# Attention and FFN kernel: one shared pool of single-bank PSUM tiles, key halves split straight from PSUM, reordered first loads, explicit issue order for some DMAs, and new pacing of filler work

A Trainium2 kernel in Tile, reviewed for correctness before it was run.

## The reference

~~~python
import numpy as np
import jax
import jax.numpy as jnp
def _softmax(x, axis=-1):
    return jax.nn.softmax(x, axis=axis)
def _gelu(x):
    return jax.nn.gelu(x, approximate=True)
def _silu(x):
    return jax.nn.silu(x)
def _sigmoid(x):
    return jax.nn.sigmoid(x)
def _layernorm(x, axis=-1, eps=1e-05):
    m = jnp.mean(x, axis=axis, keepdims=True)
    v = jnp.var(x, axis=axis, keepdims=True)
    return (x - m) / jnp.sqrt(v + eps)
def _scatter_add(tgt, idx, src, axis=0):
    return tgt.at[idx].add(src)
def _segment_sum(src, seg, n):
    return jax.ops.segment_sum(src, seg, n)
kernel_name = 'mk_seq_postln_d1_jaxref_r4_c802eb'
def setup_inputs(seed: int=0):
    np.random.seed(seed)
    _w = jnp.asarray
    def _L0_attn_setup():
        import jax, jax.numpy as jnp
        import numpy as np
        import math
        D_MODEL = 512
        NUM_HEADS = 16
        HEAD_DIM = D_MODEL // NUM_HEADS
        key = jax.random.key(seed)
        k_x, k_wqkv, k_bqkv, k_wo, k_bo = jax.random.split(key, 5)
        B, S = (2, 512)
        scale = 1.0 / math.sqrt(D_MODEL)
        return {'x': jax.random.normal(k_x, (B, S, D_MODEL), dtype=jnp.float32), 'w_qkv': jax.random.normal(k_wqkv, (3 * D_MODEL, D_MODEL), dtype=jnp.float32) * scale, 'b_qkv': jax.random.normal(k_bqkv, (3 * D_MODEL,), dtype=jnp.float32) * 0.01, 'w_out': jax.random.normal(k_wo, (D_MODEL, D_MODEL), dtype=jnp.float32) * scale, 'b_out': jax.random.normal(k_bo, (D_MODEL,), dtype=jnp.float32) * 0.01}
    _L0_attn_in = _L0_attn_setup()
    def _L0_ffn_setup():
        import jax, jax.numpy as jnp
        import numpy as np
        @jax.custom_vjp
        def ste_sign(x):
            return jnp.sign(x)
        def _ste_fwd(x):
            return (jnp.sign(x), None)
        def _ste_bwd(_, g):
            return (g,)
        ste_sign.defvjp(_ste_fwd, _ste_bwd)
        D_MODEL = 512
        D_HIDDEN = 2048
        key = jax.random.key(seed)
        k_x, k_up, k_dn = jax.random.split(key, 3)
        x = jax.random.normal(k_x, (2, 512, D_MODEL), dtype=jnp.float32)
        up_weight = jax.random.normal(k_up, (D_HIDDEN, D_MODEL), dtype=jnp.float32) * 0.02
        down_weight = jax.random.normal(k_dn, (D_MODEL, D_HIDDEN), dtype=jnp.float32) * 0.02
        up_scale = jnp.ones((D_HIDDEN,), dtype=jnp.float32)
        down_scale = jnp.ones((D_MODEL,), dtype=jnp.float32)
        output_scale = jnp.ones((1,), dtype=jnp.float32)
        return {'x': x, 'up_weight': up_weight, 'down_weight': down_weight, 'up_scale': up_scale, 'down_scale': down_scale, 'output_scale': output_scale}
    _L0_ffn_in = _L0_ffn_setup()
    _d = {'L0_attn_x': _L0_attn_in['x'], 'L0_attn_w_qkv': _L0_attn_in['w_qkv'], 'L0_attn_b_qkv': _L0_attn_in['b_qkv'], 'L0_attn_w_out': _L0_attn_in['w_out'], 'L0_attn_b_out': _L0_attn_in['b_out'], 'L0_ffn_up_weight': _L0_ffn_in['up_weight'], 'L0_ffn_down_weight': _L0_ffn_in['down_weight'], 'L0_ffn_up_scale': _L0_ffn_in['up_scale'], 'L0_ffn_down_scale': _L0_ffn_in['down_scale'], 'L0_ffn_output_scale': _L0_ffn_in['output_scale']}
    _x0 = _d['L0_attn_x']
    _d['L0_attn_x'] = jax.random.normal(jax.random.fold_in(jax.random.key(seed), 1), (2, 1024, 512), dtype=_x0.dtype)
    del _x0
    return _d
def reference(L0_attn_x, L0_attn_w_qkv, L0_attn_b_qkv, L0_attn_w_out, L0_attn_b_out, L0_ffn_up_weight, L0_ffn_down_weight, L0_ffn_up_scale, L0_ffn_down_scale, L0_ffn_output_scale):
    def _L0_attn_ref(x, w_qkv, b_qkv, w_out, b_out):
        import jax, jax.numpy as jnp
        import numpy as np
        import math
        D_MODEL = 512
        NUM_HEADS = 16
        HEAD_DIM = D_MODEL // NUM_HEADS
        B, S, D = x.shape
        H, Hd = (NUM_HEADS, HEAD_DIM)
        qkv = jnp.einsum('bsd,ed->bse', x, w_qkv) + b_qkv
        qkv = qkv.reshape(B, S, 3, H, Hd)
        q = jnp.transpose(qkv[:, :, 0], (0, 2, 1, 3))
        k = jnp.transpose(qkv[:, :, 1], (0, 2, 1, 3))
        v = jnp.transpose(qkv[:, :, 2], (0, 2, 1, 3))
        scores = jnp.einsum('bhqd,bhkd->bhqk', q, k) / math.sqrt(Hd)
        causal = jnp.triu(jnp.full((S, S), -jnp.inf, dtype=scores.dtype), k=1)
        scores = scores + causal[None, None]
        attn = jax.nn.softmax(scores, axis=-1)
        out = jnp.einsum('bhqk,bhkd->bhqd', attn, v)
        out = jnp.transpose(out, (0, 2, 1, 3)).reshape(B, S, D)
        return jnp.einsum('bsd,ed->bse', out, w_out) + b_out
    def _L0_ffn_ref(x, up_weight, down_weight, up_scale, down_scale, output_scale):
        import jax, jax.numpy as jnp
        import numpy as np
        @jax.custom_vjp
        def ste_sign(x):
            return jnp.sign(x)
        def _ste_fwd(x):
            return (jnp.sign(x), None)
        def _ste_bwd(_, g):
            return (g,)
        ste_sign.defvjp(_ste_fwd, _ste_bwd)
        D_MODEL = 512
        D_HIDDEN = 2048
        up_w = ste_sign(up_weight)
        down_w = ste_sign(down_weight)
        hidden = jnp.einsum('bsd,hd->bsh', x, up_w) * up_scale
        hidden = jax.nn.relu(hidden)
        out = jnp.einsum('bsh,dh->bsd', hidden, down_w) * down_scale
        return out * output_scale
    x = L0_attn_x
    x = _layernorm(x + _L0_attn_ref(x, L0_attn_w_qkv, L0_attn_b_qkv, L0_attn_w_out, L0_attn_b_out), axis=-1)
    x = _layernorm(x + _L0_ffn_ref(x, L0_ffn_up_weight, L0_ffn_down_weight, L0_ffn_up_scale, L0_ffn_down_scale, L0_ffn_output_scale), axis=-1)
    return x
_drawn_inputs = setup_inputs
def setup_inputs(seed=0):
    import zlib
    import numpy as np
    out = dict(_drawn_inputs(seed))
    spreads = {'L0_ffn_up_scale': (1.0, 0.2), 'L0_ffn_down_scale': (1.0, 0.2)}
    factors = {'L0_attn_b_qkv': 6.112, 'L0_attn_b_out': 6.961}
    for name, (base, spread) in spreads.items():
        noise = np.random.default_rng([zlib.crc32(name.encode()), seed]).standard_normal(out[name].shape)
        drawn = base * np.exp(spread * noise) if base else spread * noise
        out[name] = jnp.asarray(drawn.astype(out[name].dtype))
    for name, factor in factors.items():
        out[name] = (out[name] * factor).astype(out[name].dtype)
    return out
~~~

## The kernel before

This version passed the check below.

~~~python
import math
from contextlib import ExitStack
import concourse.bass as bass
import concourse.tile as tile
from concourse import mybir
from concourse.bass import ts
from concourse.masks import make_identity
from concourse._compat import with_exitstack
F32 = mybir.dt.float32
F32R = mybir.dt.float32r
AF = mybir.ActivationFunctionType
ALU = mybir.AluOpType
AX = mybir.AxisListType
PSUM = bass.MemoryType.PSUM
PE = mybir.EngineType.PE
P = 128
EPS = 1e-5
HASTE = 400
MASKED = -3.0e38
@with_exitstack
def kernel_body(
    ctx: ExitStack,
    tc: tile.TileContext,
    x: bass.AP,
    xT: bass.AP,
    w_qkvT: bass.AP,
    b_qkvP: bass.AP,
    b_v: bass.AP,
    w_outT: bass.AP,
    b_out: bass.AP,
    up_wT: bass.AP,
    down_wT: bass.AP,
    up_scaleP: bass.AP,
    down_scale: bass.AP,
    output_scale: bass.AP,
    out: bass.AP,
    B: int,
    H: int,
):
    nc = tc.nc
    NT, D = x.shape
    F = up_wT.shape[1]
    S = NT // B
    HD = D // H
    NC = D // P
    HPC = P // HD
    NQ = S // P
    NFC = F // P
    TB = 512
    TPB = TB // P
    scale = 1.0 / math.sqrt(HD)
    NU = HPC
    const = ctx.enter_context(tc.tile_pool(name="const", bufs=1))
    ident = const.tile([P, P], F32, tag="ident", name="ident")
    make_identity(nc, ident)
    mask = const.tile([P, P], F32, tag="mask", name="mask")
    nc.gpsimd.memset(mask, 0.0)
    nc.gpsimd.affine_select(
        out=mask,
        in_=mask,
        compare_op=ALU.is_ge,
        fill=MASKED,
        base=0,
        pattern=[[-1, P]],
        channel_multiplier=1,
    )
    epst = const.tile([P, 1], F32, tag="eps", name="epst")
    nc.gpsimd.memset(epst, EPS)
    bqk = const.tile([P, b_qkvP.shape[1]], F32, tag="bqk", name="bqk")
    nc.gpsimd.dma_start(bqk, b_qkvP)
    ups = const.tile([P, NFC], F32, tag="ups", name="ups")
    nc.gpsimd.dma_start(ups, up_scaleP)
    osc = const.tile([P, 1], F32, tag="osc", name="osc")
    nc.gpsimd.dma_start(osc, output_scale.to_broadcast([P, 1]))
    bo = const.tile([P, D], F32, tag="bo", name="bo")
    nc.gpsimd.dma_start(bo, b_out.to_broadcast([P, D]))
    x1 = [const.tile([P, NQ, D], F32, tag=f"x1_{b}", name=f"x1_{b}") for b in range(B - 1)]
    p_sc = ctx.enter_context(tc.tile_pool(name="p_sc", bufs=2, space=PSUM))
    p_t = ctx.enter_context(tc.tile_pool(name="p_t", bufs=2, space=PSUM))
    p_o = ctx.enter_context(tc.tile_pool(name="p_o", bufs=1, space=PSUM))
    p_f = ctx.enter_context(tc.tile_pool(name="p_f", bufs=1, space=PSUM))
    bank = {"held": False}
    def hold(name):
        bank["held"] = True
        return p_f.tile([P, 4, P], F32, tag="f", name=name)
    def drop():
        bank["held"] = False
    up, down, raws = [], [], []
    NG = NFC // 4
    def fetch(src):
        w = raws[-1].tile([P, NC, TB], F32, tag="raw", name="raw")
        nc.sync.dma_start(w, src.rearrange("(c p) f -> p c f", p=P))
        return w
    def fetch_down(g, pool):
        down.append(pool.tile([P, 4, D], F32R, tag=f"dn{g}", name=f"dn{g}"))
        return fetch(down_wT[g * 4 * P : (g + 1) * 4 * P, :])
    xts = []
    def early():
        upp = ctx.enter_context(tc.tile_pool(name="up", bufs=1, side="right"))
        raws.append(ctx.enter_context(tc.tile_pool(name="raw", bufs=1, side="right")))
        xts.append(ctx.enter_context(tc.tile_pool(name="xt0", bufs=1, side="right")))
        for g in range(F // TB):
            up.append(upp.tile([P, NC, TB], F32R, tag=f"up{g}", name=f"up{g}"))
            w = fetch(up_wT[:, ts(g, TB)])
            yield
            nc.scalar.activation(up[g], w, AF.Sign)
    def turn(tb, parts):
        b, t0 = divmod(tb * TPB, NQ)
        hi = xts[tb % 2].tile([P, NC, TB], F32R, tag="x1H", name=f"x1H_{tb}")
        lo = xts[tb % 2].tile([P, NC, TB], F32R, tag="x1L", name=f"x1L_{tb}")
        for t in range(TPB):
            tp = hold(f"tpx_{tb}_{t}")
            for c in range(NC):
                nc.tensor.transpose(tp[:, c, :], x1[b][:, t0 + t, ts(c, P)], ident)
                if c < NC - 1:
                    yield 1
            nc.scalar.copy(hi[:, :, ts(t, P)], tp)
            nc.vector.tensor_tensor(
                lo[:, :, ts(t, P)], tp, hi[:, :, ts(t, P)].bitcast(F32), ALU.subtract
            )
            drop()
            yield 1
        parts[tb] = hi, lo
    with ExitStack() as c1:
        right = c1.enter_context(ExitStack())
        wp = right.enter_context(tc.tile_pool(name="wqkv", bufs=2, side="right"))
        hl = right.enter_context(tc.tile_pool(name="halves", bufs=1, side="right"))
        kqs = [
            right.enter_context(tc.tile_pool(name="stacks0", bufs=1, side="right")),
            c1.enter_context(tc.tile_pool(name="stacks1", bufs=1)),
        ]
        vp = c1.enter_context(tc.tile_pool(name="v", bufs=2))
        wop = c1.enter_context(tc.tile_pool(name="wout", bufs=1))
        pbuf = c1.enter_context(tc.tile_pool(name="probs", bufs=4))
        ptb = c1.enter_context(tc.tile_pool(name="probsT", bufs=8))
        sm = c1.enter_context(tc.tile_pool(name="small", bufs=6))
        rows = c1.enter_context(tc.tile_pool(name="rows", bufs=1))
        ap = c1.enter_context(tc.tile_pool(name="atT", bufs=1))
        load = {"DVE": 0.0, "ACT": 0.0}
        def evict(out, in_, n):
            cost = {"DVE": 60 + n / 0.96, "ACT": 170 + n / 1.2}
            e = min(load, key=lambda k: load[k] + cost[k])
            load[e] += cost[e]
            if e == "DVE":
                nc.vector.tensor_copy(out, in_)
            else:
                nc.scalar.copy(out, in_)
        inputs, weights, made, plain = {}, {}, {}, {}
        def load_x(b):
            t = const.tile([P, NC, S], F32, tag="xT", name=f"xT_{b}")
            for t0 in range(0, S, TB):
                for c in range(NC):
                    nc.sync.dma_start(
                        t[:, c, t0 : t0 + TB], xT[ts(c, P), b * S + t0 : b * S + t0 + TB]
                    )
            inputs[b] = t
        def load_w(b, e):
            w = wp.tile([P, NC, 3, P], F32, tag="w", name=f"w_{b}_{e}")
            for n in (1, 0, 2):
                nc.scalar.dma_start(
                    w[:, :, n, :],
                    w_qkvT[:, n * D + e * P : n * D + (e + 1) * P].rearrange(
                        "(c p) f -> p c f", p=P
                    ),
                )
            weights[b, e] = w
        def product(b, e, n, t0, full):
            xt, w = inputs[b], weights[b, e]
            ps = hold(f"ps_{b}_{e}_{n}_{t0}").rearrange("p a b -> p (a b)")
            for c in range(NC):
                nc.tensor.matmul(
                    ps,
                    lhsT=w[:, c, n, :],
                    rhs=xt[:, c, t0 : t0 + TB],
                    start=(c == 0),
                    stop=(c == NC - 1),
                )
                if c < NC - 1:
                    yield 4
            bias = bqk[:, n * NC + e : n * NC + e + 1]
            if n == 0:
                nc.vector.tensor_scalar(full, ps, bias, scale, ALU.add, ALU.mult)
            else:
                nc.scalar.activation(full, ps, AF.Identity, bias=bias)
            drop()
        def values_of(b, e, v, t0):
            xt, w = inputs[b], weights[b, e]
            ps = hold(f"ps_{b}_{e}_v_{t0}")
            for t in range(4):
                for c in range(NC):
                    nc.tensor.matmul(
                        ps[:, t, :],
                        lhsT=xt[:, c, t0 + t * P : t0 + (t + 1) * P],
                        rhs=w[:, c, 2, :],
                        start=(c == 0),
                        stop=(c == NC - 1),
                    )
                    if (t, c) != (3, NC - 1):
                        yield 1
            evict(v[:, t0 // P : t0 // P + 4, :], ps, 4 * P)
            drop()
        def split(hi, lo, t0, full):
            h = hi[:, t0 : t0 + TB]
            nc.gpsimd.tensor_copy(h, full)
            nc.gpsimd.tensor_tensor(lo[:, t0 : t0 + TB], full, h.bitcast(F32), ALU.subtract)
        def stack(st, n, hi, lo, t0):
            for g in range(4):
                half = (hi, lo)[g % 2 if n else g // 2]
                for u in range(NU):
                    nc.sync.dma_start(
                        st[ts(g, HD), u, t0:].bitcast(F32), half[ts(u, HD), t0:].bitcast(F32)
                    )
        def stacks(b, e):
            pool = kqs[(b * NC + e) % 2]
            return [
                pool.tile([P, NU, S], F32R, tag=f"st{n}", name=f"st_{b}_{e}_{n}") for n in range(2)
            ]
        def new_halves(b, e, n):
            return [
                hl.tile([P, S], F32R, tag=k, name=f"{k}_{b}_{e}_{n}") for k in ("hi", "lo")
            ]
        def new_full(b, e, n, t0):
            return hl.tile([P, TB], F32, tag="full", name=f"full_{b}_{e}_{n}_{t0}", bufs=2)
        def project(b, e):
            if e == 0:
                load_x(b)
            load_w(b, e)
            st = stacks(b, e)
            v = vp.tile([P, NQ, P], F32, tag="v", name=f"v_{b}_{e}")
            for n in (1, 0):
                hi, lo = new_halves(b, e, n)
                for t0 in range(0, S, TB):
                    full = new_full(b, e, n, t0)
                    yield from product(b, e, n, t0, full)
                    split(hi, lo, t0, full)
                    yield 4
                stack(st[n], n, hi, lo, 0)
            for t0 in range(0, S, TB):
                yield from values_of(b, e, v, t0)
                yield 1
            made[b, e] = (*st, v)
        def first_half():
            load_x(0)
            load_w(0, 0)
            v = vp.tile([P, NQ, P], F32, tag="v", name="v_0_0")
            kq = ptb.tile([P, 8, P], F32, tag="pt", name="kq")
            for n in (1, 0):
                full = kq[:, 4 * n : 4 * n + 4, :].rearrange("p a b -> p (a b)")
                yield from product(0, 0, n, 0, full)
                yield 4
            yield from values_of(0, 0, v, 0)
            yield 1
            plain[0, 0] = kq, v
        def second_half():
            kq, v = plain[0, 0]
            st = stacks(0, 0)
            hi, lo = new_halves(0, 0, 1)
            full = new_full(0, 0, 1, TB)
            yield from product(0, 0, 1, TB, full)
            split(hi, lo, 0, kq[:, 4:8, :].rearrange("p a b -> p (a b)"))
            split(hi, lo, TB, full)
            stack(st[1], 1, hi, lo, 0)
            yield 4
            full = new_full(0, 0, 0, TB)
            yield from product(0, 0, 0, TB, full)
            hi, lo = new_halves(0, 0, 0)
            split(hi, lo, TB, full)
            stack(st[0], 0, hi, lo, TB)
            yield 4
            yield from values_of(0, 0, v, TB)
            yield 1
            made[0, 0] = (*st, v)
        PROJECT = 2 * 2 * NC * 4 + NQ * NC
        wout = wop.tile([P, NC, D], F32, tag="wout", name="wout")
        class Unit:
            def __init__(self, b, e, i, heads):
                self.e, self.i, self.heads = e, i, heads
                self.n = f"{b}_{e}_{i}_{heads[0]}"
                self.N, self.W = (i + 1) * P, 2 * TB // len(heads)
                if (b, e) in made:
                    self.q4, self.k4, self.v = made[b, e]
                else:
                    self.kq, self.v = plain[b, e]
            def scores(self):
                i, N, W, n, G = self.i, self.N, self.W, self.n, len(self.heads)
                sc = p_sc.tile([P, 2 * TB], F32, tag="sc", name=f"sc_{n}")
                for j, u in enumerate(self.heads):
                    for k0 in range(0, N, TB):
                        k1 = min(k0 + TB, N)
                        if hasattr(self, "kq"):
                            q = self.kq[ts(u, HD), i, :]
                            k = self.kq[ts(u, HD), 4 : 5 + i, :].rearrange("p a b -> p (a b)")
                        else:
                            q, k = self.q4[:, u, ts(i, P)], self.k4[:, u, k0:k1]
                        nc.tensor.matmul(
                            sc[:, j * W + k0 : j * W + k1], lhsT=q, rhs=k, start=True, stop=True
                        )
                        if (j, k1) != (G - 1, N):
                            yield
                sc3 = sc.rearrange("p (g w) -> p g w", g=G)
                nc.vector.tensor_tensor(
                    sc3[:, :, ts(i, P)],
                    sc3[:, :, ts(i, P)],
                    mask[:, None, :].to_broadcast([P, G, P]),
                    ALU.add,
                )
                nm = sm.tile([P, G], F32, tag="nm", name=f"nm_{n}")
                nc.vector.tensor_reduce(nm, sc3[:, :, :N], AX.X, ALU.max, negate=True)
                pr = pbuf.tile([P, 2 * TB], F32, tag="pr", name=f"pr_{n}")
                sums = sm.tile([P, G], F32, tag="sums", name=f"sums_{n}")
                for j in range(G):
                    nc.scalar.activation(
                        pr[:, j * W : j * W + N],
                        sc[:, j * W : j * W + N],
                        AF.Exp,
                        bias=nm[:, j : j + 1],
                        accum_out=sums[:, j : j + 1],
                    )
                nc.vector.reciprocal(sums, sums)
                for j in range(G):
                    nc.gpsimd.tensor_scalar(
                        pr[:, j * W : j * W + N],
                        pr[:, j * W : j * W + N],
                        sums[:, j : j + 1],
                        1.0,
                        ALU.mult,
                        ALU.mult,
                    )
                self.pr = pr
                load["DVE"] += 400 + G * (P + N) / 0.96
                load["ACT"] += G * (390 + N / 1.2)
                yield
            def transposes(self):
                n, W = self.n, self.W
                blocks = [
                    j * W + k * P for j in range(len(self.heads)) for k in range(self.i + 1)
                ]
                pt = self.pt = ptb.tile([P, 8, P], F32, tag="pt", name=f"pt_{n}")
                for g in range(0, len(blocks), 4):
                    some = blocks[g : g + 4]
                    tp = p_t.tile([P, 4, P], F32, tag="tp", name=f"tp_{n}_{g}")
                    for k, at in enumerate(some):
                        nc.tensor.transpose(tp[:, k, :], self.pr[:, at : at + P], ident)
                        if k < len(some) - 1:
                            yield
                    m = len(some)
                    evict(pt[:, g : g + m, :], tp[:, :m, :], m * P)
                    yield
        class Step:
            def __init__(self, b, e, i, groups):
                self.b, self.e, self.i = b, e, i
                self.units = [Unit(b, e, i, g) for g in groups]
                assert [u for g in groups for u in g] == list(range(NU))
                self.cost = 128 * NU * (i + 1)
            def values(self):
                b, e, i = self.b, self.e, self.i
                if b not in atT:
                    while out_of_heads:
                        fill(1)
                    atT[b] = ap.tile([P, NC, S], F32, tag="atT", name=f"atT_{b}")
                to = p_o.tile([P, P], F32, tag="po", name=f"po_{b}_{e}_{i}")
                v = self.units[0].v
                each = [
                    (u, x.pt, j * (i + 1))
                    for x in self.units
                    for j, u in enumerate(x.heads)
                ][::-1]
                with tc.high_priority(offset=HASTE), tc.manual_schedule(engines={PE}):
                    for k in range(i, -1, -1):
                        for u, pt, at in each:
                            nc.tensor.matmul(
                                to[ts(u, HD), :],
                                lhsT=v[:, k, ts(u, HD)],
                                rhs=pt[:, at + k, :],
                                start=(k == i),
                                stop=(k == 0),
                            )
                nc.vector.tensor_scalar(
                    atT[b][:, e, ts(i, P)],
                    to,
                    bqk[:, 2 * NC + e : 2 * NC + e + 1],
                    None,
                    ALU.add,
                )
                if e == NC - 1:
                    out_of_heads.append(output(b, i))
        atT, out_of_heads, mv, done = {}, [], {}, {}
        def output(b, i):
            xb = rows.tile([P, D], F32, tag="xb", name=f"xb_{b}_{i}")
            nc.sync.dma_start(xb, x[ts(b * NQ + i, P), :])
            nc.gpsimd.tensor_tensor(xb, xb, bo, ALU.add)
            yield 4
            py = hold(f"py_{b}_{i}").rearrange("p a b -> p (a b)")
            for c in range(NC):
                nc.tensor.matmul(
                    py,
                    lhsT=atT[b][:, c, ts(i, P)],
                    rhs=wout[:, c, :],
                    start=(c == 0),
                    stop=(c == NC - 1),
                )
                if c < NC - 1:
                    yield 4
            if b == len(x1):
                x1.append(const.tile([P, NQ, D], F32, tag="xT", name=f"x1_{b}"))
            y = x1[b][:, i, :]
            nc.vector.tensor_tensor(y, py, xb, ALU.add)
            drop()
            st = sm.tile([P, 6], F32, tag="st", name=f"st_{b}_{i}")
            nc.vector.bn_stats(st, y)
            nc.vector.bn_aggr(mv[b][:, i, :], st)
            done[b] = done.get(b, 0) + 1
            if done[b] == NQ:
                m, yb = mv[b], x1[b]
                rs = sm.tile([P, NQ], F32, tag="rs", name=f"rs_{b}")
                nc.scalar.activation(rs, m[:, :, 1], AF.Sqrt, bias=epst)
                nc.vector.reciprocal(rs, rs)
                for t in range(NQ):
                    nc.vector.tensor_scalar(
                        yb[:, t, :],
                        yb[:, t, :],
                        m[:, t, 0:1],
                        rs[:, t : t + 1],
                        ALU.subtract,
                        ALU.mult,
                    )
            yield 4
        chunks = [(b, e) for b in range(B) for e in range(NC)]
        def grouped(i, most):
            g = min(most, 4 if i < 2 else 2 if i < 4 else 1)
            return [list(range(u, u + g)) for u in range(0, NU, g)]
        ALL = 128 * NU * NQ * (NQ + 1) / 2
        filler, owed = iter(()), 0.0
        current = None
        def fill(budget):
            nonlocal owed, current
            owed += budget
            while owed > 0:
                if current is None or not bank["held"]:
                    current = out_of_heads[0] if out_of_heads else filler
                got = next(current, None)
                if got is not None:
                    owed -= got
                elif current is filler:
                    owed = 0.0
                    return
                else:
                    out_of_heads.pop(0)
        def between(first, second, budget):
            a, z = list(first), list(second)
            n = max(len(a), len(z), 1)
            done = [0, 0]
            for k in range(n):
                for s, gens in enumerate((a, z)):
                    want = (k + 1) * len(gens) // n
                    while done[s] < want:
                        gens[done[s]]()
                        done[s] += 1
                fill(budget / n)
        def products(gen, n):
            return [lambda: next(gen)] * n
        def run(step, before, budget):
            n = max(len(step.units) if step else 0, len(before.units) if before else 0)
            for k in range(n):
                a, z = [], []
                if step and k < len(step.units):
                    u = step.units[k]
                    a = products(u.scores(), len(u.heads) * (1 if u.N <= TB else 2))
                if before and k < len(before.units):
                    u = before.units[k]
                    z = products(u.transposes(), len(u.heads) * (u.i + 1))
                between(a, z, budget / n)
        for got in first_half():
            pass
        late, parts = [], {}
        for at, (b, e) in enumerate(chunks):
            last = at + 1 == len(chunks)
            if e == 0:
                mv[b] = sm.tile([P, NQ, 2], F32, tag=f"mv{b}", name=f"mv_{b}", bufs=1)
            if last:
                right.close()
                signs = early()
                next(signs)
                filler = turn(0, parts)
            elif at:
                filler = project(*chunks[at + 1])
            tiles = range(NQ)
            for k, i in enumerate(tiles):
                if at == 0 and k == 0:
                    filler = second_half()
                elif at == 0 and k == NQ // 2:
                    while (b, e) not in made:
                        fill(1)
                    filler, owed = project(*chunks[at + 1]), 0.0
                    nc.sync.dma_start(wout, w_outT.rearrange("(c p) e -> p c e", p=P))
                if last and k:
                    next(signs, None)
                s = Step(b, e, i, grouped(i, 2 if (b, e) not in made else 4))
                if at:
                    share = 1.1 * PROJECT / ALL
                else:
                    share = (0.5 / 10 if k < NQ // 2 else 1.1 / 26) * PROJECT / (128 * NU)
                run(s, late[-1] if late else None, share * s.cost)
                if len(late) == 2:
                    late.pop(0).values()
                late.append(s)
            fill(2 * PROJECT)
            owed = 0.0
        run(None, late[-1], 0)
        for s in late:
            s.values()
        fill(2 * PROJECT)
    hp = ctx.enter_context(tc.tile_pool(name="hid", bufs=5))
    dnp = ctx.enter_context(tc.tile_pool(name="down", bufs=1))
    raws.append(ctx.enter_context(tc.tile_pool(name="raw2", bufs=2)))
    xts.append(ctx.enter_context(tc.tile_pool(name="xt1", bufs=1)))
    op = ctx.enter_context(tc.tile_pool(name="outs", bufs=3))
    sm2 = ctx.enter_context(tc.tile_pool(name="small2", bufs=4))
    dsc = op.tile([P, D], F32, tag="dsc", name="dsc", bufs=1)
    nc.gpsimd.dma_start(dsc, down_scale.to_broadcast([P, D]))
    coming = [fetch_down(g, dnp) for g in (0, 1)]
    for tb in range(NT // TB):
        final = tb + 1 == NT // TB
        b, t0 = divmod(tb * TPB, NQ)
        hi, lo = parts.pop(tb)
        banks = [p_sc.tile([P, 2 * TB], F32, tag="sc", name=f"pd_{tb}_{t}") for t in range(2)]
        pds = [banks[t // 2][:, ts(t % 2, D)] for t in range(TPB)]
        hids = {}
        behind = 4 if final else 2
        def second(f, t):
            for n, h in enumerate(hids[f]):
                nc.tensor.matmul(
                    pds[t],
                    lhsT=h[:, ts(t, P)],
                    rhs=down[f // 4][:, f % 4, :],
                    start=(f == 0 and n == 0),
                    stop=(f == NFC - 1 and n == 1),
                )
        order = ExitStack()
        if tb == 0:
            order.enter_context(tc.manual_schedule(engines={mybir.EngineType.Activation}))
        for f in range(NFC):
            pu = p_t.tile([P, 4, P], F32, tag="tp", name=f"pu_{tb}_{f}")
            pu = pu.rearrange("p a b -> p (a b)")
            for c in range(NC):
                for n, xp in enumerate((hi, lo)):
                    nc.tensor.matmul(
                        pu,
                        lhsT=up[f // TPB][:, c, ts(f % TPB, P)],
                        rhs=xp[:, c, :],
                        start=(c == 0 and n == 0),
                        stop=(c == NC - 1 and n == 1),
                    )
            hf = hp.tile([P, TB], F32, tag="hf", name=f"hf_{tb}_{f}", bufs=3)
            nc.scalar.activation(hf, pu, AF.Relu, scale=ups[:, f : f + 1])
            if tb == 0 and f % 4 == 0:
                g = f // 4
                nc.scalar.activation(down[g], coming[g], AF.Sign)
                if g + 2 < NG:
                    coming.append(fetch_down(g + 2, dnp))
            hh = hp.tile([P, TB], F32R, tag="hh", name=f"hh_{tb}_{f}")
            nc.vector.tensor_copy(hh, hf)
            hl = hp.tile([P, TB], F32R, tag="hl", name=f"hl_{tb}_{f}")
            nc.vector.tensor_tensor(hl, hf, hh.bitcast(F32), ALU.subtract)
            hids[f] = hh, hl
            if f >= behind:
                for t in range(TPB):
                    second(f - behind, t)
        order.close()
        if not final:
            for got in turn(tb + 1, parts):
                pass
        for t in range(TPB):
            for f in range(NFC - behind, NFC):
                second(f, t)
            y = op.tile([P, D], F32, tag="y", name=f"y_{tb}_{t}")
            nc.vector.scalar_tensor_tensor(y, pds[t], osc, dsc, ALU.mult, ALU.mult)
            adder = nc.vector if final and t + 1 == TPB else nc.gpsimd
            adder.tensor_tensor(y, y, x1[b][:, t0 + t, :], ALU.add)
            st = sm2.tile([P, 6], F32, tag="st", name=f"st2_{tb}_{t}")
            nc.vector.bn_stats(st, y)
            m = sm2.tile([P, 2], F32, tag="m", name=f"m2_{tb}_{t}")
            nc.vector.bn_aggr(m, st)
            rs = sm2.tile([P, 1], F32, tag="rs", name=f"rs2_{tb}_{t}")
            nc.scalar.activation(rs, m[:, 1:2], AF.Sqrt, bias=epst)
            nc.vector.reciprocal(rs, rs)
            nc.vector.tensor_scalar(y, y, m[:, 0:1], rs, ALU.subtract, ALU.mult)
            nc.sync.dma_start(out[ts(tb * TPB + t, P), :], y)
def kernel(
    L0_attn_x,
    L0_attn_w_qkv,
    L0_attn_b_qkv,
    L0_attn_w_out,
    L0_attn_b_out,
    L0_ffn_up_weight,
    L0_ffn_down_weight,
    L0_ffn_up_scale,
    L0_ffn_down_scale,
    L0_ffn_output_scale,
):
    import numpy as np
    import concourse.bacc as bacc
    from concourse.bass_utils import run_bass_kernel_spmd
    heads = 16
    x = np.asarray(L0_attn_x)
    B, S, D = x.shape
    x = x.reshape(B * S, D)
    b_qkv, up_scale = np.asarray(L0_attn_b_qkv), np.asarray(L0_ffn_up_scale)
    arrays = {
        "x": x,
        "xT": x.T,
        "w_qkvT": np.asarray(L0_attn_w_qkv).T,
        "b_qkvP": b_qkv.reshape(-1, P).T,
        "b_v": b_qkv[2 * D :].reshape(1, D),
        "w_outT": np.asarray(L0_attn_w_out).T,
        "b_out": np.asarray(L0_attn_b_out).reshape(1, D),
        "up_wT": np.asarray(L0_ffn_up_weight).T,
        "down_wT": np.asarray(L0_ffn_down_weight).T,
        "up_scaleP": up_scale.reshape(-1, P).T,
        "down_scale": np.asarray(L0_ffn_down_scale).reshape(1, D),
        "output_scale": np.asarray(L0_ffn_output_scale).reshape(1, 1),
    }
    arrays = {f"in_{k}": np.ascontiguousarray(a) for k, a in arrays.items()}
    nc = bacc.Bacc("TRN2", target_bir_lowering=False, num_devices=1)
    args = [
        nc.dram_tensor(k, a.shape, mybir.dt.from_np(a.dtype), kind="ExternalInput").ap()
        for k, a in arrays.items()
    ]
    args.append(nc.dram_tensor("out_0", x.shape, F32, kind="ExternalOutput").ap())
    with tile.TileContext(nc) as tc:
        kernel_body(tc, *args, B=B, H=heads)
    r = run_bass_kernel_spmd(nc, [arrays], core_ids=[0])
    return r.results[0]["out_0"].reshape(B, S, D)
~~~

## The change

The three small PSUM pools become one pool of four single-bank slots, so that transposes, value products, projections and FFN products can each use whichever bank is free. Keys are now split into their high and low F32R halves directly out of PSUM by ScalarE and VectorE, which takes that work off GpSimd. The first loads are reordered so that the first product starts earlier, and the residual and output-weight loads are queued behind more urgent work with `issue_after`. Projection work is spread unevenly over a chunk by `ahead`, and the next FFN block's transposes run inside the current block's loop.

~~~diff
--- before.py
+++ after.py
@@ -75,15 +75,15 @@
     bo = const.tile([P, D], F32, tag="bo", name="bo")
     nc.gpsimd.dma_start(bo, b_out.to_broadcast([P, D]))
     x1 = [const.tile([P, NQ, D], F32, tag=f"x1_{b}", name=f"x1_{b}") for b in range(B - 1)]
     p_sc = ctx.enter_context(tc.tile_pool(name="p_sc", bufs=2, space=PSUM))
-    p_t = ctx.enter_context(tc.tile_pool(name="p_t", bufs=2, space=PSUM))
-    p_o = ctx.enter_context(tc.tile_pool(name="p_o", bufs=1, space=PSUM))
-    p_f = ctx.enter_context(tc.tile_pool(name="p_f", bufs=1, space=PSUM))
+    p_s = ctx.enter_context(tc.tile_pool(name="p_s", bufs=4, space=PSUM))
+    def one_bank(name):
+        return p_s.tile([P, 4, P], F32, tag="s", name=name)
     bank = {"held": False}
     def hold(name):
         bank["held"] = True
-        return p_f.tile([P, 4, P], F32, tag="f", name=name)
+        return one_bank(name)
     def drop():
         bank["held"] = False
     up, down, raws = [], [], []
     NG = NFC // 4
@@ -144,28 +144,28 @@
             if e == "DVE":
                 nc.vector.tensor_copy(out, in_)
             else:
                 nc.scalar.copy(out, in_)
-        inputs, weights, made, plain = {}, {}, {}, {}
-        def load_x(b):
-            t = const.tile([P, NC, S], F32, tag="xT", name=f"xT_{b}")
-            for t0 in range(0, S, TB):
+        inputs, weights, made, plain, latest = {}, {}, {}, {}, {}
+        def load_x(b, blocks=range(0, S, TB)):
+            if b not in inputs:
+                inputs[b] = const.tile([P, NC, S], F32, tag="xT", name=f"xT_{b}")
+            for t0 in blocks:
                 for c in range(NC):
                     nc.sync.dma_start(
-                        t[:, c, t0 : t0 + TB], xT[ts(c, P), b * S + t0 : b * S + t0 + TB]
+                        inputs[b][:, c, t0 : t0 + TB], xT[ts(c, P), b * S + t0 : b * S + t0 + TB]
                     )
-            inputs[b] = t
-        def load_w(b, e):
-            w = wp.tile([P, NC, 3, P], F32, tag="w", name=f"w_{b}_{e}")
-            for n in (1, 0, 2):
-                nc.scalar.dma_start(
-                    w[:, :, n, :],
+        def load_w(b, e, queues):
+            if (b, e) not in weights:
+                weights[b, e] = wp.tile([P, NC, 3, P], F32, tag="w", name=f"w_{b}_{e}")
+            for n, queue in queues:
+                queue.dma_start(
+                    weights[b, e][:, :, n, :],
                     w_qkvT[:, n * D + e * P : n * D + (e + 1) * P].rearrange(
                         "(c p) f -> p c f", p=P
                     ),
                 )
-            weights[b, e] = w
-        def product(b, e, n, t0, full):
+        def product(b, e, n, t0):
             xt, w = inputs[b], weights[b, e]
             ps = hold(f"ps_{b}_{e}_{n}_{t0}").rearrange("p a b -> p (a b)")
             for c in range(NC):
                 nc.tensor.matmul(
@@ -176,14 +176,15 @@
                     stop=(c == NC - 1),
                 )
                 if c < NC - 1:
                     yield 4
+            return ps
+        def with_bias(b, e, n, full, ps):
             bias = bqk[:, n * NC + e : n * NC + e + 1]
             if n == 0:
                 nc.vector.tensor_scalar(full, ps, bias, scale, ALU.add, ALU.mult)
             else:
                 nc.scalar.activation(full, ps, AF.Identity, bias=bias)
-            drop()
         def values_of(b, e, v, t0):
             xt, w = inputs[b], weights[b, e]
             ps = hold(f"ps_{b}_{e}_v_{t0}")
             for t in range(4):
@@ -198,18 +199,21 @@
                     if (t, c) != (3, NC - 1):
                         yield 1
             evict(v[:, t0 // P : t0 // P + 4, :], ps, 4 * P)
             drop()
-        def split(hi, lo, t0, full):
-            h = hi[:, t0 : t0 + TB]
-            nc.gpsimd.tensor_copy(h, full)
-            nc.gpsimd.tensor_tensor(lo[:, t0 : t0 + TB], full, h.bitcast(F32), ALU.subtract)
-        def stack(st, n, hi, lo, t0):
+        def split(hi, lo, full):
+            nc.gpsimd.tensor_copy(hi, full)
+            nc.gpsimd.tensor_tensor(lo, full, hi.bitcast(F32), ALU.subtract)
+        def split_keys(b, e, hi, lo, ps):
+            bias = bqk[:, NC + e : NC + e + 1]
+            nc.scalar.activation(hi, ps, AF.Identity, bias=bias)
+            nc.vector.scalar_tensor_tensor(lo, ps, bias, hi.bitcast(F32), ALU.add, ALU.subtract)
+        def stack(st, n, hi, lo, to, at):
             for g in range(4):
                 half = (hi, lo)[g % 2 if n else g // 2]
                 for u in range(NU):
-                    nc.sync.dma_start(
-                        st[ts(g, HD), u, t0:].bitcast(F32), half[ts(u, HD), t0:].bitcast(F32)
+                    latest["SP"] = nc.sync.dma_start(
+                        st[ts(g, HD), u, to].bitcast(F32), half[ts(u, HD), at].bitcast(F32)
                     )
         def stacks(b, e):
             pool = kqs[(b * NC + e) % 2]
             return [
@@ -218,55 +222,67 @@
         def new_halves(b, e, n):
             return [
                 hl.tile([P, S], F32R, tag=k, name=f"{k}_{b}_{e}_{n}") for k in ("hi", "lo")
             ]
-        def new_full(b, e, n, t0):
-            return hl.tile([P, TB], F32, tag="full", name=f"full_{b}_{e}_{n}_{t0}", bufs=2)
         def project(b, e):
             if e == 0:
                 load_x(b)
-            load_w(b, e)
+            if (b, e) not in weights:
+                load_w(b, e, [(n, nc.scalar) for n in (1, 0, 2)])
             st = stacks(b, e)
             v = vp.tile([P, NQ, P], F32, tag="v", name=f"v_{b}_{e}")
             for n in (1, 0):
                 hi, lo = new_halves(b, e, n)
                 for t0 in range(0, S, TB):
-                    full = new_full(b, e, n, t0)
-                    yield from product(b, e, n, t0, full)
-                    split(hi, lo, t0, full)
+                    ps = yield from product(b, e, n, t0)
+                    block = slice(t0, t0 + TB)
+                    if n:
+                        split_keys(b, e, hi[:, block], lo[:, block], ps)
+                    else:
+                        full = hl.tile([P, TB], F32, tag="full", name=f"full_{b}_{e}_{t0}", bufs=2)
+                        with_bias(b, e, n, full, ps)
+                        split(hi[:, block], lo[:, block], full)
+                    drop()
                     yield 4
-                stack(st[n], n, hi, lo, 0)
+                stack(st[n], n, hi, lo, slice(0, S), slice(0, S))
             for t0 in range(0, S, TB):
                 yield from values_of(b, e, v, t0)
                 yield 1
             made[b, e] = (*st, v)
         def first_half():
-            load_x(0)
-            load_w(0, 0)
+            load_w(0, 0, [(1, nc.scalar)])
+            load_x(0, [0])
+            load_w(0, 0, [(0, nc.sync), (2, nc.sync)])
+            load_x(0, [TB])
             v = vp.tile([P, NQ, P], F32, tag="v", name="v_0_0")
             kq = ptb.tile([P, 8, P], F32, tag="pt", name="kq")
             for n in (1, 0):
-                full = kq[:, 4 * n : 4 * n + 4, :].rearrange("p a b -> p (a b)")
-                yield from product(0, 0, n, 0, full)
+                ps = yield from product(0, 0, n, 0)
+                with_bias(0, 0, n, kq[:, 4 * n : 4 * n + 4, :].rearrange("p a b -> p (a b)"), ps)
+                drop()
                 yield 4
             yield from values_of(0, 0, v, 0)
             yield 1
             plain[0, 0] = kq, v
         def second_half():
             kq, v = plain[0, 0]
             st = stacks(0, 0)
             hi, lo = new_halves(0, 0, 1)
-            full = new_full(0, 0, 1, TB)
-            yield from product(0, 0, 1, TB, full)
-            split(hi, lo, 0, kq[:, 4:8, :].rearrange("p a b -> p (a b)"))
-            split(hi, lo, TB, full)
-            stack(st[1], 1, hi, lo, 0)
+            one, two = slice(0, TB), slice(TB, S)
+            split(hi[:, one], lo[:, one], kq[:, 4:8, :].rearrange("p a b -> p (a b)"))
+            stack(st[1], 1, hi, lo, one, one)
+            ps = yield from product(0, 0, 1, TB)
+            split_keys(0, 0, hi[:, two], lo[:, two], ps)
+            drop()
+            stack(st[1], 1, hi, lo, two, two)
             yield 4
-            full = new_full(0, 0, 0, TB)
-            yield from product(0, 0, 0, TB, full)
-            hi, lo = new_halves(0, 0, 0)
-            split(hi, lo, TB, full)
-            stack(st[0], 0, hi, lo, TB)
+            ps = yield from product(0, 0, 0, TB)
+            qh = ptb.tile([P, 2, TB], F32R, tag="pt", name="qh")
+            full = hl.tile([P, TB], F32, tag="full", name="full_0_0", bufs=2)
+            with_bias(0, 0, 0, full, ps)
+            drop()
+            split(qh[:, 0, :], qh[:, 1, :], full)
+            stack(st[0], 0, qh[:, 0, :], qh[:, 1, :], two, one)
             yield 4
             yield from values_of(0, 0, v, TB)
             yield 1
             made[0, 0] = (*st, v)
@@ -317,9 +333,9 @@
                         accum_out=sums[:, j : j + 1],
                     )
                 nc.vector.reciprocal(sums, sums)
                 for j in range(G):
-                    nc.gpsimd.tensor_scalar(
+                    latest["POOL"] = nc.gpsimd.tensor_scalar(
                         pr[:, j * W : j * W + N],
                         pr[:, j * W : j * W + N],
                         sums[:, j : j + 1],
                         1.0,
@@ -337,9 +353,9 @@
                 ]
                 pt = self.pt = ptb.tile([P, 8, P], F32, tag="pt", name=f"pt_{n}")
                 for g in range(0, len(blocks), 4):
                     some = blocks[g : g + 4]
-                    tp = p_t.tile([P, 4, P], F32, tag="tp", name=f"tp_{n}_{g}")
+                    tp = one_bank(f"tp_{n}_{g}")
                     for k, at in enumerate(some):
                         nc.tensor.transpose(tp[:, k, :], self.pr[:, at : at + P], ident)
                         if k < len(some) - 1:
                             yield
@@ -357,9 +373,9 @@
                 if b not in atT:
                     while out_of_heads:
                         fill(1)
                     atT[b] = ap.tile([P, NC, S], F32, tag="atT", name=f"atT_{b}")
-                to = p_o.tile([P, P], F32, tag="po", name=f"po_{b}_{e}_{i}")
+                to = one_bank(f"po_{b}_{e}_{i}")[:, 0, :]
                 v = self.units[0].v
                 each = [
                     (u, x.pt, j * (i + 1))
                     for x in self.units
@@ -386,10 +402,12 @@
                     out_of_heads.append(output(b, i))
         atT, out_of_heads, mv, done = {}, [], {}, {}
         def output(b, i):
             xb = rows.tile([P, D], F32, tag="xb", name=f"xb_{b}_{i}")
-            nc.sync.dma_start(xb, x[ts(b * NQ + i, P), :])
-            nc.gpsimd.tensor_tensor(xb, xb, bo, ALU.add)
+            with tc.issue_after(latest["SP"].ins):
+                nc.sync.dma_start(xb, x[ts(b * NQ + i, P), :])
+            with tc.issue_after(latest["POOL"].ins):
+                nc.gpsimd.tensor_tensor(xb, xb, bo, ALU.add)
             yield 4
             py = hold(f"py_{b}_{i}").rearrange("p a b -> p (a b)")
             for c in range(NC):
                 nc.tensor.matmul(
@@ -430,8 +448,11 @@
             g = min(most, 4 if i < 2 else 2 if i < 4 else 1)
             return [list(range(u, u + g)) for u in range(0, NU, g)]
         ALL = 128 * NU * NQ * (NQ + 1) / 2
         filler, owed = iter(()), 0.0
+        def ahead(cost):
+            x = cost / ALL
+            return x * 1.25 if x < 0.55 else 0.6875 + (x - 0.55) * 0.6945
         current = None
         def fill(budget):
             nonlocal owed, current
             owed += budget
@@ -483,25 +504,27 @@
                 next(signs)
                 filler = turn(0, parts)
             elif at:
                 filler = project(*chunks[at + 1])
-            tiles = range(NQ)
-            for k, i in enumerate(tiles):
-                if at == 0 and k == 0:
+            past = 0.0
+            for i in range(NQ):
+                if at == 0 and i == 0:
                     filler = second_half()
-                elif at == 0 and k == NQ // 2:
+                elif at == 0 and i == NQ // 2:
                     while (b, e) not in made:
                         fill(1)
                     filler, owed = project(*chunks[at + 1]), 0.0
-                    nc.sync.dma_start(wout, w_outT.rearrange("(c p) e -> p c e", p=P))
-                if last and k:
+                    with tc.issue_after(latest["SP"].ins):
+                        nc.sync.dma_start(wout, w_outT.rearrange("(c p) e -> p c e", p=P))
+                if last and i:
                     next(signs, None)
                 s = Step(b, e, i, grouped(i, 2 if (b, e) not in made else 4))
                 if at:
-                    share = 1.1 * PROJECT / ALL
+                    share = PROJECT * (ahead(past + s.cost) - ahead(past))
                 else:
-                    share = (0.5 / 10 if k < NQ // 2 else 1.1 / 26) * PROJECT / (128 * NU)
-                run(s, late[-1] if late else None, share * s.cost)
+                    share = (0.5 / 10 if i < NQ // 2 else 1.2 / 26) * PROJECT * (i + 1)
+                past += s.cost
+                run(s, late[-1] if late else None, share)
                 if len(late) == 2:
                     late.pop(0).values()
                 late.append(s)
             fill(2 * PROJECT)
@@ -535,14 +558,14 @@
                     rhs=down[f // 4][:, f % 4, :],
                     start=(f == 0 and n == 0),
                     stop=(f == NFC - 1 and n == 1),
                 )
+        turning = iter(()) if final else turn(tb + 1, parts)
         order = ExitStack()
         if tb == 0:
             order.enter_context(tc.manual_schedule(engines={mybir.EngineType.Activation}))
         for f in range(NFC):
-            pu = p_t.tile([P, 4, P], F32, tag="tp", name=f"pu_{tb}_{f}")
-            pu = pu.rearrange("p a b -> p (a b)")
+            pu = one_bank(f"pu_{tb}_{f}").rearrange("p a b -> p (a b)")
             for c in range(NC):
                 for n, xp in enumerate((hi, lo)):
                     nc.tensor.matmul(
                         pu,
@@ -565,12 +588,14 @@
             hids[f] = hh, hl
             if f >= behind:
                 for t in range(TPB):
                     second(f - behind, t)
+            if not final and f % 2 and f >= NFC // 2:
+                for _ in range(TPB):
+                    next(turning, None)
         order.close()
-        if not final:
-            for got in turn(tb + 1, parts):
-                pass
+        for got in turning:
+            pass
         for t in range(TPB):
             for f in range(NFC - behind, NFC):
                 second(f, t)
             y = op.tile([P, D], F32, tag="y", name=f"y_{tb}_{t}")
~~~

## The check

The check is the build for the chip, then a run in the instruction-level simulator with its race detector on. The run must end, and the outputs must be finite and agree with the reference within bounds. The ways it can end:

A. it passes
B. a data race: two accesses to the same memory (SBUF, PSUM or DRAM) that nothing orders, a PSUM bank conflict among them
C. a semaphore race: a wait that different increments can meet, or an increment or clear that is not ordered with a wait and can change what the wait sees
D. deadlock or hang: instructions wait on each other for ever, whether the build finds the cycle, the simulator stops, or the run times out
E. NaN or inf turns up in an output or on the way
F. wrong values: finite, but they differ from the reference by more than the check allows
G. a read of memory that was never written or still holds another tile's data, or an access out of bounds
H. the build refuses the kernel: no space, an operand or instruction that the hardware rules do not allow, or a check of the builder such as low-precision accumulation
I. the chip stops the program with an error

## The review, before the run

**PSUM space.** `p_sc` holds 2 tiles of 2 banks and `p_s` holds 4 of one bank, which makes 8 banks. Every `one_bank` tile is `[P, 4, P]` F32, exactly 2 KiB.

**Slots of tag "s".** This place deserves the least trust, because four kinds of tile now share one first-write order.
- In code order, at most one held tile is open. `fill` changes `current` only when `bank["held"]` is false, and every path calls `drop()` before its next non-product yield.
- At most one `tp` is open, since each is evicted before the next is taken. `po` is taken and read inside `values()`, after the transposes of that run have closed.
- Two or three live tiles against four slots leave no cycle. The high priority on the `po` matmuls cannot put their first write ahead of earlier tiles.

**Oversubscribed `pr`.** In a step of four units, the Exp of unit j is written before the last transpose of the previous step's unit j. That makes 5 live tiles against `bufs=4`.
- The last transpose must therefore run ahead of that Exp. No `fill` lies between the two inside one `between` iteration, so no "s" tile ordered before that `tp` depends on the blocked Exp.
- The GpSimd add tied to `latest["POOL"]` is traced after the transpose, and its `py` comes later in slot order. No loop closes.

**Slots of tag "pt".** Steady state is 4 + 4 = 8 of 8. `kq` and `qh` exist only while steps have two units, giving at most 2 + 2 + 2 = 6. `second_half` is drained before step 4 by `while (b, e) not in made`. `qh` is 4096 bytes per partition, the same as `pt`.

**Accumulation bits.** Per the Trainium skill's PSUM page, a starting matmul clears bits only in its bank and the 32-partition quadrants it writes. The four heads of `to` lie in four quadrants of a private bank. Held products sit in other banks, so interleaved groups cannot clear each other.

**Key split.** ACT writes `hi = ps + bias` as F32R. DVE then writes `(ps + bias) - hi` through `scalar_tensor_tensor`, with one PSUM tensor input, which that page allows. The read of `hi` orders the engines. `turn` already writes F32R from ScalarE. The stack orders (`g % 2` for keys, `g // 2` for queries) still give all four cross products.

**First chunk.** Keys are stacked as `one, one` and `two, two`; queries as `two, one` from `qh`. The first half of `st[0]` stays unwritten, but only steps i ≥ 4 read `q4`, at columns 512 and up. Steps 0 to 3 use `kq`.

**Loads.** All three parts of `w_0_0` and both blocks of `xT_0` are loaded once. `project` finds no `weights` entry for later chunks and loads them itself.

**Pacing.** `ahead` ends at 1.0. Chunk (0,3) gets 96 + 192 = 288 units against 96 for the projection plus 6 × 20 for outputs, so `made[1, 0]` exists in time. `v` of the next chunk is first written after 64 units, when the v tile two chunks older is dead.

**`issue_after`.** Each edge points to an instruction earlier in the code on the same engine. `latest["SP"]` and `latest["POOL"]` are set before any use. These edges only add order and replace no data dependency. The reliance on `.ins` of the returned instruction is a small build risk.

**FFN turning.** `turn` yields 16 times. Odd f from 9 to 15 make 16 calls, one closed tile per visit, and the trailing loop sets `parts[tb + 1]`. It writes `xts[(tb + 1) % 2]` while the block reads the other pool. The ACT manual order for tb 0 includes the copies in code order, and all their sources are earlier.

**Python scope.** `x` in `ahead` is local, and the loop no longer uses `k`.

Chances: A 85%, B 2%, C 1%, D 5%, E 1%, F 2%, G 1%, H 3%, I 0%.

Forecast: A

## The result

The version passed the check. It also gave the right result on a Trainium2 chip.

## Why

The run shows that the version builds, ends and is right. The reasons below come from reading the code. No run with a part left out is shown, so every slip named here is not run.

**Shared banks.** `p_sc` takes four banks and `p_s` with `bufs=4` takes the other four, so space is exact. A fifth slot would not fit. Tiles of tag "s" take slots in code order, so the first write of an earlier one must never need something that can only happen after a later one has taken its slot.
- A product fills its tile over several yields, and `tp` and `po` tiles are written in between. They need slots of their own while the product stays open.
- `fill` changes generator only under `if current is None or not bank["held"]`, so one product tile is open at a time. Each `tp` goes to `evict`, and each `po` to a `tensor_scalar` in the same call.
- With a single slot, a `tp` traced between a product's matmuls would wait for that product. The product's later matmuls and its eviction do not need that `tp`, so this wait alone closes no cycle. Four slots leave room.

**Keys split from PSUM.** `split_keys` reads `ps` twice: ScalarE writes `hi`, then VectorE computes `(ps + bias) - hi`. VectorE's read of `hi` puts it after ScalarE, so the two reads of the bank do not overlap.
- The bank is now kept until `hi` and `lo` have their slots, which are single. They become free after every `stack` DMA that reads the previous halves, 16 for each call. Those DMAs and the scores that free their stacks are all earlier in code order, and none of them needs the new product.
- `hi` must be the rounded value actually stored. A residual against anything else would lose the low part. The code reads `hi.bitcast(F32)`.

**First loads.** `load_x(0, [0])` and `load_x(0, [TB])` fill one tile because of `if b not in inputs`. Without that guard the second call would make a new tile, and the first product would read columns 0 to 511 of it, never written. `load_w` has the same guard.

**First chunk's queries.** `stack(st[0], 0, qh[:, 0, :], qh[:, 1, :], two, one)` writes columns 512 to 1023 from a 512-column source. Using `two` on both sides would run past `qh`. Columns 0 to 511 of `st[0]` stay unwritten. Steps 0 to 3 use `kq`, since 28.8 of the 48 units of `second_half` are granted before the units of step 3 are made, and the loop `while (b, e) not in made` sits before step 4, whose first query column is 512.

**Pacing.** PROJECT is 2·2·4·4 + 8·4 = 96. `ahead` reaches 0.6875 + 0.45·0.6945 = 1.0, and `fill(2 * PROJECT)` adds 192. In chunk (0,3) six outputs cost 6·20 = 120, so 216 of 288 is spent and `made[1, 0]` exists before its first `Unit`. Without the final fill, 96 would not cover 216 and that `Unit` would find neither `made` nor `plain`.

**Issue order.** Each `issue_after` names an instruction already traced on the same engine, so these edges point backwards.

**FFN transposes.** Visits at f = 9, 11, 13 and 15 make 16 calls and close four tiles. `parts[tb] = hi, lo` follows the sixteenth yield, so the trailing `for got in turning` is needed. Without it `parts.pop(tb)` would fail in the next block.

The evidence does not settle which order the scheduler chose, how many "s" slots were ever live together, or whether fewer would do.

## On a chip

The chip run agrees with the simulator pass, since it gave the right result. The check counts a PSUM bank conflict as a race, and the version passed it; the Trainium skill's "PSUM — Partial Sum Buffer" page describes an overlap of two engines in one bank and quadrant as an error with wrong reads. Nothing shown says that the chip result covers every timing.

## The review in hindsight

The forecast was right. The step that decided it was "Two or three live tiles against four slots leave no cycle", backed by the rule that `fill` changes generator only when no bank is held, and by the order of Exp and last transpose for `pr`. The counts of `ahead`, of the 288 units and of the 16 turn calls hold as written.

There is a real gap. The key split was checked for operands, engine order and stack order ("The read of `hi` orders the engines."), but not for the slots of `hi` and `lo`. The old code staged the product in `full`, with two slots, so up to two products could leave their banks while `hi` and `lo` still waited for DMAs. The new code writes the single-slot `hi` and `lo` straight from PSUM, so the bank waits for the previous halves' `stack` DMAs. The review never followed that wait. `new_halves`, with `hl` at `bufs=1`, shows it, and tracing it back to earlier scores shows that no cycle closes.

## What to carry to other kernels

When several PSUM tags are merged into one, list the tiles of the new tag in code order, check that the first write of none needs something that can only run after a later one, and count how many can be open at once against the slots. When a staging buffer is removed, ask what the source bank now waits for, and follow that wait to its end, since an instruction that stands earlier in the code can itself wait for a slot that a later one frees, as the Exp does for `pr` here. When one load is broken into several calls, check that they share one tile. When a generator is advanced a fixed number of times, count its yields and see what stands after the last one.
